# A change to a kernel

A Trainium2 kernel in raw Bass. Each change is traced through the code before it is run; then its result is given, and at the end why.

## The inputs

The reference program's inputs, by name, type and shape:

~~~text
x: float32 [4, 512, 512]
ctx_1024: float32 [4, 512, 256]
mask_BxS2_bf1: bool [4, 512]
L0_xattn_Wq: float32 [128, 256]
L0_xattn_bq: float32 [128]
L0_xattn_Wk: float32 [128, 256]
L0_xattn_bk: float32 [128]
L0_ffn_gate_w: float32 [8, 512]
L0_ffn_expert_fc1: float32 [8, 352, 512]
L0_ffn_expert_fc2: float32 [8, 352, 512]
L0_ffn_expert_proj: float32 [8, 512, 352]
L0_ffn_shared_fc1: float32 [1408, 512]
L0_ffn_shared_fc2: float32 [1408, 512]
L0_ffn_shared_proj: float32 [512, 1408]
L0_ffn_shared_gate_w: float32 [1, 512]
L1_xattn_Wq: float32 [512, 2048]
L1_xattn_Wk: float32 [256, 1024]
L1_xattn_Wv: float32 [256, 1024]
L1_xattn_Wo: float32 [2048, 512]
L1_ffn_SU_ug: float32 [512]
L1_ffn_SU_dp: float32 [2048]
L1_ffn_Wscale_ug: float32 [4096]
L1_ffn_Wscale_dp: float32 [512]
L1_ffn_W_up: float32 [2048, 512]
L1_ffn_W_gate: float32 [2048, 512]
L1_ffn_W_down: float32 [512, 2048]
~~~

## The kernel

This version passes the check below. Parts that the changes do not touch are left out, as marked.

~~~python
from contextlib import ExitStack
import numpy as np
import concourse.bass as bass
from concourse import mybir
F32 = mybir.dt.float32
F32R = mybir.dt.float32r
U8 = mybir.dt.uint8
I32 = mybir.dt.int32
ALU = mybir.AluOpType
ACT = mybir.ActivationFunctionType
AX = mybir.AxisListType
P = 128
B, S, C = 4, 512, 512
CV = 256
TOK = B * S
NT = TOK // P
TT = S // P
# ... lines 18 to 20 left out
E, F_MOE, F_SHARED = 8, 352, 1408
# ... lines 22 to 28 left out
SUBS = SLOTS // P
# ... lines 30 to 44 left out
        self.n, self.bank = n, bank
# ... lines 46 to 52 left out
def ln_buffers(sb, sem, xn):
    R = Bag()
    R.xTh, R.xTl = sb("xT_hi", [P, KC, TOK], F32R), sb("xT_lo", [P, KC, TOK], F32R)
    R.stats = sb("ln_stats", [P, NT, 6], F32)
    R.mv = sb("ln_mean_var", [P, NT, 2], F32)
    R.veps = sb("ln_var_eps", [P, NT], F32)
    R.rstd = sb("ln_rstd", [P, NT], F32)
    R.mhalf = sb("ln_minus_half", [P, TT], F32)
    R.xn = xn
    R.chain = sem("ln_chain")
    R.stats_done = sem("ln_stats_done")
    R.pool_chain = sem("ln_pool_chain")
    R.rstd_ready = sem("ln_rstd_ready")
    R.xn_ready = sem("ln_xn_ready")
    R.xn_turned = sem("ln_xn_turned")
    R.hi_ready = sem("ln_hi_ready")
    R.xT_ready = sem("ln_xT_ready")
    return R
def ln_gpsimd(pool, R, shift=None):
    ch = Chain(pool, R.pool_chain)
    ch.link(pool.memset(R.mhalf[:], -0.5))
    def rstd(b):
# ... lines 75 to 78 left out
        if shift is not None:
# ... lines 80 to 84 left out
def ln_vector(dve, R, x, dst, bank, stored=None):
# ... lines 86 to 89 left out
    def norm(t):
# ... lines 91 to 94 left out
        if t >= len(R.xn):
            dve.wait_ge(R.xn_turned, t - len(R.xn) + 1)
            if stored is not None:
# ... lines 98 to 100 left out
    def low(t):
        dve.wait_ge(R.hi_ready, t + 1)
        hi, lo = dst(t)
        dve.tensor_tensor(lo, bank(t)[:].rearrange("p (k n) -> p k n", k=KC), f32(hi),
                          ALU.subtract).then_inc(R.xT_ready, 1)
    return stats, norm, low
def ln_tensor(pe, R, ident, bank):
# ... lines 108 to 118 left out
def program(nc, io):
# ... lines 120 to 125 left out
    with ExitStack() as top:
        x = top.enter_context(nc.sbuf_tensor("x", [P, NT, C], F32))
        ident = top.enter_context(nc.sbuf_tensor("ident", [P, P], F32))
# ... lines 129 to 133 left out
        with ExitStack() as moe:
            sb, _, _ = scope(nc, moe, "route")
# ... lines 136 to 139 left out
            gated_ffn(nc, io, G, "moe", weights=io["shared_w"], down=None, NG=3, GC=4, LAST=3)
# ... lines 141 to 144 left out
        gated_ffn(nc, io, G, "ffn", weights=io["ffn_w"], down=fold_dram, NG=4, GC=4, LAST=4)
# ... lines 146 to 155 left out
def channel_attention(nc, io, G):
    WD_LAG = 2
    with ExitStack() as ctx:
        sb, ps, sem = scope(nc, ctx, "ca")
        first_sem = sem("first")
        R = ln_buffers(sb, sem, xn=[sb(f"xn{i}", [P, C], F32) for i in range(2)])
# ... lines 162 to 189 left out
        M = Bag()
        M.ident_loaded = sem("ident_loaded")
        M.small_loaded = sem("small_loaded")
        M.const_loaded = sem("const_loaded")
        M.w_hi = sem("w_hi")
        M.w_ready = sem("w_ready")
        M.ctx_hi = sem("ctx_hi")
        M.ctx_ready = sem("ctx_ready")
        M.had_ready = sem("had_ready")
        M.qk_done = sem("qk_done")
        M.qk_hi = sem("qk_hi")
        M.qk_ready = sem("qk_ready")
        M.s_done = sem("s_done")
        M.max_ready = sem("max_ready")
        M.exp_done = sem("exp_done")
        M.norm_ready = sem("norm_ready")
        M.a_turned = sem("a_turned")
        M.a_hi = sem("a_hi")
        M.a_ready = sem("a_ready")
        M.x_done = sem("x_done")
        M.x_added = sem("x_added")
        M.chain = sem("chain")
        M.wd_scaled = sem("wd_scaled")
        M.wd_hi = sem("wd_hi")
        M.wd_ready = sem("wd_ready")
        M.wd_done = sem("wd_done")
        M.wd_out = sem("wd_out")
# ... lines 217 to 219 left out
        with nc.Block() as block:
# ... lines 221 to 346 left out
            def _(dve):
                ch = Chain(dve, M.chain)
                stats, norm, low = ln_vector(dve, R, x, xT_tile(R), lambda t: psT)
# ... lines 350 to 390 left out
                for i in range(NT):
# ... lines 392 to 403 left out
                    low(i)
# ... lines 405 to 409 left out
            def _(pe):
                turn_x = ln_tensor(pe, R, ident, lambda t: psT)
# ... lines 412 to 442 left out
                    pe.matmul(psW[:], hadr[:], wdl[n % 2][:], start=False, stop=True).then_inc(M.wd_done, 1)
                def weighted(t):
                    b = t // TT
                    if t % TT == 0:
                        pe.wait_ge(M.a_ready, t + TT)
                    pe.wait_ge(R.xT_ready, t + 1)
                    if t >= 1:
                        pe.wait_ge(M.x_added, t)
                    tok = slice(t * P, (t + 1) * P)
                    for k in range(KC):
                        last = product(pe, psX[:], (R.xTh[:, k, tok], R.xTl[:, k, tok]),
                                       (Ah[b % 2][:, k, :], Al[b % 2][:, k, :]), k == 0, k == KC - 1)
                    last.then_inc(M.x_done, 1)
                pe.wait_ge(M.w_ready, 1)
                qk(0)
                scores(0)
                scores(1)
                pe.wait_ge(M.ident_loaded, 16)
                for i in range(NT + TT):
                    b, tt = divmod(i, TT)
                    if i < NT:
                        turn(i)
                        if i >= 1:
                            pe.wait_ge(R.xT_ready, i)
                        turn_x(i)
                        if i + 2 < NT:
                            scores(i + 2)
                    if 0 <= i - WD_LAG < NF:
                        wd(i - WD_LAG)
                    if i >= TT:
                        weighted(i - TT)
                    if tt == 0 and b + 1 < B:
                        qk(b + 1)
def gated_ffn(nc, io, G, name, weights, down, NG, GC, LAST):
    moe = name == "moe"
    XN = 4 if moe else 2
    STEPS = B * GC
    COUNT_STEP = 7
    LINKS = 2
    with ExitStack() as ctx:
        sb, ps, sem = scope(nc, ctx, name)
        x, ident = G.x, G.ident
        raw = [sb(f"w_raw{j}", [P, WSLICE], F32) for j in range(GC)]
        whi = [sb(f"w_hi{j}", [P, WSLICE], F32R) for j in range(GC)]
        wlo = [sb(f"w_lo{j}", [P, WSLICE], F32R) for j in range(GC)]
        act_out = [sb(f"silu{i}", [P, S], F32) for i in range(2)]
        hhi = [sb(f"hidden_hi{i}", [P, S], F32R) for i in range(2)]
        hlo = [sb(f"hidden_lo{i}", [P, S], F32R) for i in range(2)]
        psG = [ps(f"ps_gate{i}") for i in range(2)]
        psU = [ps(f"ps_up{i}") for i in range(2)]
# ... lines 493 to 499 stand in the diff
        M.gate_done = sem("gate_done")
        M.up_done = sem("up_done")
        M.silu_done = sem("silu_done")
        M.hidden_steps = sem("hidden_steps")
        M.hidden_ready = sem("hidden_ready")
        M.hidden_free = sem("hidden_free")
        M.y_added = sem("y_added")
        M.const_loaded = sem("const_loaded")
        M.stored = sem("stored")
        M.prep = sem("prep")
        M.prep_pool = sem("prep_pool")
        M.prep_pe = sem("prep_pe")
        M.prep_act = sem("prep_act")
        M.normed = sem("normed")
        M.flown = sem("flown")
        M.rot_done = sem("rot_done")
        M.rot_hi = sem("rot_hi")
        M.rot_ready = sem("rot_ready")
        M.fold_loaded = sem("fold_loaded")
        M.fold_stored = sem("fold_stored")
        M.now_ready = sem("now_ready")
        raw_loaded = [sem(f"raw_loaded{j}") for j in range(GC)]
        raw_parts = 1 if down is None else 2
        if moe:
            gr = sb("router", [P, KC, RG], F32)
            grh, grl = sb("router_hi", [P, KC, RG], F32R), sb("router_lo", [P, KC, RG], F32R)
            consts = sb("route_consts", [P, E * E + E + TILES], F32)
            lower = consts[:, 0:E * E].rearrange("p (a b) -> p a b", a=E)
            fills = consts[:, E * E:E * E + E]
            tiles = consts[:, E * E + E:]
            sums = sb("sums", [P, 2, P], F32)
            sums_r = sb("sums_r", [P, 2, P], F32R)
            lg = sb("logits", [P, NT, RG], F32)
            pr = sb("probs", [P, NT, E], F32)
            sc1 = sb("row_scratch", [P, NT], F32)
            sig = sb("shared_gate", [P, NT], F32)
            beats = sb("beats", [P, NT // 4, E, E], F32)
            ties = sb("ties", [P, NT // 4, E, E], F32)
            rank = sb("rank", [P, NT, E], F32)
            first = [sb(f"is_entry{k}", [P, NT, E], F32) for k in range(2)]
            chosen = sb("chosen", [P, NT, E], F32R)
            slot = sb("slot", [P, NT, E], F32)
            scr = sb("route_scratch", [P, NT, E], F32)
            load = sb("expert_load", [P, E], F32)
            ntile = sb("expert_tiles", [P, E], F32)
            start = sb("expert_start", [P, E], F32)
            end = sb("expert_end", [P, E], F32)
            ge = sb("tile_past", [P, TILES, E], F32)
            te = sb("tile_expert_f", [P, TILES], F32)
            posf = [sb(f"slot_f{k}", [P, NT], F32) for k in range(2)]
            low7 = sb("slot_low", [P, NT], I32)
            high = sb("slot_high", [P, NT], I32)
            place = [sb(f"table_place{k}", [P, NT], I32) for k in range(2)]
            ids = sb("token_ids", [P, NT], I32)
            nothing = sb("zeros", [P, TILES * SUBS], I32)
            xn_stored = [sem(f"xn_stored{i}") for i in range(XN)]
            M.routed = sem("routed")
            M.counted = sem("counted")
            M.route_chain = sem("route_chain")
            M.places_ready = sem("places_ready")
            M.fill_ready = sem("fill_ready")
            M.table_filled = sem("table_filled")
            M.scattered = sem("scattered")
            M.table_loaded = sem("table_loaded")
            FOLD = 32
            fold = [sb(f"fold{i}", [P, NF, FOLD], F32) for i in range(2)]
        else:
            had = sb("h128", [P, P], F32)
            hadr = sb("h128_r", [P, P], F32R)
            half_turned = sb("butterfly", [P, C], F32)
            shift = sb("ln_shift", [P, NT], F32)
            su_ug = sb("su_ug", [P, C], F32)
            tabs = sb("tables", [P, 3, NF], F32)
            scales = sb("scales", [P, 2, NF], F32)
            now = sb("scales_now", [P, 2, GC], F32)
            uTh, uTl = sb("uT_hi", [P, KC, S], F32R), sb("uT_lo", [P, KC, S], F32R)
        def u_tile(t):
            tt = t % TT
# ... lines 578 to 592 stand in the diff
            if NG == 3:
                body(1, GC, "middle")
            else:
                with eng.Fori(1, NG - 1) as g:
                    body(g, GC, "middle")
            body(NG - 1, LAST, "last")
        with nc.Block() as block:
            @block.sync
            def _(sp):
                if moe:
                    sp.dma_start(gr[:], io["router"]).then_inc(M.const_loaded, 16)
                    sp.dma_start(consts[:], io["route_consts"].partition_broadcast(P)).then_inc(M.const_loaded, 16)
                    sp.dma_start(sums[:], io["sums"]).then_inc(M.const_loaded, 16)
                else:
                    sp.dma_start(had[:], io["h128"]).then_inc(M.const_loaded, 16)
                    sp.dma_start(su_ug[:], io["su_ug"].partition_broadcast(P)).then_inc(M.const_loaded, 16)
                    sp.dma_start(tabs[:], io["ffn_tables"]).then_inc(M.const_loaded, 16)
                def load_chunk(g, j):
                    if down is None:
                        sp.dma_start(raw[j][:], weights[g * GC + j]).then_inc(raw_loaded[j], 16)
                    else:
                        sp.dma_start(raw[j][:, 0:2 * C], weights[g * GC + j]).then_inc(raw_loaded[j], 16)
                        sp.dma_start(raw[j][:, 2 * C:], down[g * GC + j]).then_inc(raw_loaded[j], 16)
                for j in range(GC):
                    load_chunk(0, j)
                if moe:
                    for t in range(NT):
                        sp.wait_ge(R.xn_ready, t + 1)
                        sp.dma_start(G.xn_dram[t * P:(t + 1) * P, :], xn[t % XN][:]).then_inc(xn_stored[t % XN], 16)
                def refill(g, gc):
                    for j in range(gc):
                        sp.wait_ge(M.w_ready, ((g - 1) * GC + j + 1) * 3)
                        load_chunk(g, j)
                if NG == 3:
                    refill(1, GC)
                else:
                    with sp.Fori(1, NG - 1) as g:
                        refill(g, GC)
                refill(NG - 1, LAST)
                if moe:
                    for i in range(XN):
                        sp.wait_ge(xn_stored[i], 16 * (NT // XN))
                if not moe:
                    for t in range(NT):
                        sp.wait_ge(M.y_added, NT * (NG - 1) + t + 2)
                        sp.dma_start(io["out"][t // TT, (t % TT) * P:(t % TT + 1) * P, :], x[:, t, :]).then_inc(M.stored, 16)
                    sp.wait_ge(M.stored, 16 * NT)
            @block.gpsimd
            def _(pool):
                rstd = ln_gpsimd(pool, R, None if moe else shift)
                for b in range(B):
                    rstd(b)
                if moe:
# ... lines 646 to 654 left out
                            src = fold[st % 2][:].rearrange("p (a two b) c -> p a two (b c)", two=2, b=1 << st)
                            dst = fold[1 - st % 2][:].rearrange("p (a two b) c -> p a two (b c)", two=2, b=1 << st)
                            pool.tensor_tensor(dst[:, :, 0, :], src[:, :, 0, :], src[:, :, 1, :], ALU.add).then_inc(M.prep_pool, 1)
                            ch.n += 1
                            ch.link(pool.tensor_tensor(dst[:, :, 1, :], src[:, :, 0, :], src[:, :, 1, :], ALU.subtract))
                        pool.dma_start(fold_v[:, :, c], fold[0][:]).then_inc(M.fold_stored, 16)
                    pool.wait_ge(M.fold_stored, 16 * (C // FOLD))
                    pool.iota(ids[:], pattern=[[P, NT]], base=0, channel_multiplier=1).then_inc(M.fill_ready, 1)
                    pool.memset(nothing[:], 0).then_inc(M.fill_ready, 1)
                    pool.wait_ge(M.fill_ready, 2)
                    pool.dma_start(G.table_dram.rearrange("(p n) one -> p (n one)", p=P), nothing[:]).then_inc(M.table_filled, 16)
                    pool.wait_ge(M.table_filled, 16)
                    pool.wait_ge(M.places_ready, 2)
                    for k in range(2):
                        for t in range(NT):
                            pool.indirect_dma_start(
                                out=G.table_dram, out_offset=bass.IndirectOffsetOnAxis(ap=place[k][:, t:t + 1], axis=0),
                                in_=ids[:, t:t + 1], in_offset=None).then_inc(M.scattered, 16)
                    pool.wait_ge(M.scattered, 16 * 2 * NT)
                    pool.dma_start(G.slot_token[:], G.table_dram.rearrange("(p n) one -> p (n one)", p=P)).then_inc(M.table_loaded, 16)
                    pool.wait_ge(M.table_loaded, 16)
            @block.scalar
            def _(act):
                def split_hi(g, j):
                    act.wait_ge(raw_loaded[j], 16 * raw_parts * (g + 1))
                    for part in range(3):
                        c = slice(part * C, (part + 1) * C)
                        act.activation(whi[j][:, c], raw[j][:, c], ACT.Copy).then_inc(M.w_hi, 1)
                high = ln_scalar(act, R, ln_dst, ln_bank)
                def rot_high(n):
                    for half in range(2):
                        act.wait_ge(M.rot_done, 2 * n + half + 1)
                        act.activation(R.xTh[:, 2 * half:2 * half + 2, pair_columns(n)],
                                       rot_bank[half][:].rearrange("p (m n) -> p m n", m=2), ACT.Copy).then_inc(M.rot_hi, 1)
                def high_pair(n):
                    if not moe and n >= 2:
                        act.wait_ge(M.rot_done, 2 * (n - 1))
                    high(2 * n)
                    high(2 * n + 1)
                act.wait_ge(M.const_loaded, 48)
                if moe:
                    act.activation(grh[:], gr[:], ACT.Copy).then_inc(M.prep_act, 1)
                    act.activation(sums_r[:], sums[:], ACT.Copy).then_inc(M.prep_act, 1)
                else:
                    act.activation(hadr[:], had[:], ACT.Copy).then_inc(M.prep_act, 1)
                def norm_pair(n):
                    for t in (2 * n, 2 * n + 1):
                        if t % TT == 0:
                            act.wait_ge(R.rstd_ready, t // TT + 1)
                        if t >= XN:
# ... lines 705 to 722 stand in the diff
                    act.wait_ge(M.prep_pe, b + 1)
                    act.activation(lg[:, t, :], psG[0][:, 0:TT * RG].rearrange("p (t e) -> p t e", t=TT), ACT.Copy).then_inc(M.prep_act, 1)
                    act.wait_ge(M.prep_act, 3 + 2 * b)
                    act.activation(sig[:, t], lg[:, t, E], ACT.Sigmoid).then_inc(M.prep_act, 1)
                def beside(s):
                    if turned_at(s) is not None:
                        high_pair(turned_at(s))
                    if rotated_at(s) is not None:
# ... lines 731 to 737 stand in the diff
                        b, j = divmod(s, gc)
                        if s < gc - (GC - 2):
                            act.wait_ge(M.hidden_free, g * STEPS + s + 1)
                            split_hi(g, GC - 2 + s)
                        if b == B - 1 and j >= 2 and which != "last":
                            act.wait_ge(M.hidden_free, g * STEPS + s + 1)
                            split_hi(g + 1, j - 2)
                        act.wait_ge(M.gate_done, g * STEPS + s + 1)
                        act.wait_ge(M.hidden_ready, g * STEPS + s + 1)
                        if not moe and s == 0:
                            act.wait_ge(M.now_ready, g + 1)
                        ins = act.activation(act_out[s % 2][:], psG[s % 2][:], ACT.Silu, scale=1.0 if moe else now[:, 1, j:j + 1])
                        ins.then_inc(M.silu_done, 1)
                        if which == "first":
                            beside(s)
                        if moe and which == "middle" and s == 1:
                            act.wait_ge(M.prep, 3)
                            act.activation(pr[:], pr[:], ACT.Exp).then_inc(M.prep_act, 1)
                groups(act, body)
            @block.vector
            def _(dve):
                def split_lo(g, j):
                    for part in range(3):
                        c = slice(part * C, (part + 1) * C)
                        dve.wait_ge(M.w_hi, (g * GC + j) * 3 + part + 1)
                        last = dve.tensor_tensor(wlo[j][:, c], raw[j][:, c], f32(whi[j][:, c]), ALU.subtract)
                        last.then_inc(M.w_ready, 1)
                stats, norm, low = ln_vector(dve, R, x, ln_dst, ln_bank, stored=xn_stored if moe else None)
                fly = Chain(dve, M.flown)
                def scale_and_fly(t):
                    dve.wait_ge(M.normed, t + 1)
                    row = xn[t % XN]
                    fly.link(dve.tensor_tensor(row[:], row[:], su_ug[:], ALU.mult))
                    def butterfly(dst, src, view):
                        src, dst = (v[:].rearrange(view, two=2, n=P) for v in (src, dst))
                        dve.tensor_tensor(dst[:, :, 0, :], src[:, :, 0, :], src[:, :, 1, :], ALU.add).then_inc(M.flown, 1)
                        fly.n += 1
                        return dve.tensor_tensor(dst[:, :, 1, :], src[:, :, 0, :], src[:, :, 1, :], ALU.subtract)
                    fly.link(butterfly(half_turned, row, "p (a two n) -> p a two n"))
                    fly.link(butterfly(row, half_turned, "p (two a n) -> p a two n"))
                    dve.sem_inc(R.xn_ready, 1)
                def rot_low(n):
                    for half in range(2):
                        dve.wait_ge(M.rot_hi, 2 * n + half + 1)
                        rows = (slice(None), slice(2 * half, 2 * half + 2), pair_columns(n))
                        dve.tensor_tensor(R.xTl[rows], rot_bank[half][:].rearrange("p (m n) -> p m n", m=2),
                                          f32(R.xTh[rows]), ALU.subtract).then_inc(M.rot_ready, 1)
                for t in range(TT):
                    stats(t)
                ch = Chain(dve, M.prep)
                if moe:
                    dve.wait_ge(M.prep_act, 1)
                    ch.link(dve.tensor_tensor(grl[:], gr[:], f32(grh[:]), ALU.subtract))
                    rt = Chain(dve, M.route_chain)
                    def rank_experts(q):
                        if q == 0:
                            dve.wait_ge(M.prep_act, 3 + 2 * B)
# ... lines 795 to 805 left out
                    def choose():
                        for k in range(2):
                            rt.link(dve.tensor_scalar(first[k][:], rank[:], float(k), None, ALU.is_equal))
                            rt.link(dve.tensor_tensor(scr[:], pr[:], first[k][:], ALU.mult))
                            rt.link(dve.reduce_sum(G.weight[k][:], scr[:], axis=AX.X))
                        dve.tensor_tensor(chosen[:], first[0][:], first[1][:], ALU.add).then_inc(M.routed, 1)
                    def count():
                        dve.wait_ge(M.counted, 1)
                        dve.tensor_copy(slot[:], psG[1][:, 0:NT * E].rearrange("p (t e) -> p t e", t=NT)).then_inc(M.routed, 1)
                        dve.tensor_copy(load[:], psU[1][:, 0:E]).then_inc(M.routed, 1)
                        dve.wait_ge(M.routed, 3)
                    def place_tiles():
                        rt.link(dve.tensor_tensor(beats[:, 0, :, :], load[:].unsqueeze(2).broadcast_to([P, E, E]),
                                                  fills.unsqueeze(1).broadcast_to([P, E, E]), ALU.is_gt))
                        rt.link(dve.reduce_sum(ntile[:], beats[:, 0, :, :], axis=AX.X))
                        rt.link(dve.tensor_tensor(ties[:, 0, :, :], ntile[:].unsqueeze(1).broadcast_to([P, E, E]), lower, ALU.mult))
                        rt.link(dve.reduce_sum(start[:], ties[:, 0, :, :], axis=AX.X))
                        rt.link(dve.tensor_tensor(end[:], start[:], ntile[:], ALU.add))
                        rt.link(dve.tensor_tensor(ge[:], end[:].unsqueeze(1).broadcast_to([P, TILES, E]),
                                                  tiles.unsqueeze(2).broadcast_to([P, TILES, E]), ALU.is_le))
                        rt.link(dve.reduce_sum(te[:], ge[:], axis=AX.X))
                        rt.link(dve.tensor_scalar(G.tile_expert[:], te[:], float(E - 1), None, ALU.min))
                        rt.link(dve.tensor_scalar(start[:], start[:], float(SLOTS), None, ALU.mult))
                        rt.link(dve.tensor_tensor(slot[:], slot[:], start[:].unsqueeze(1).broadcast_to([P, NT, E]), ALU.add))
                    def place_entries(k):
                        rt.link(dve.tensor_tensor(scr[:], slot[:], first[k][:], ALU.mult))
                        rt.link(dve.reduce_sum(posf[k][:], scr[:], axis=AX.X))
                        rt.link(dve.tensor_copy(G.pos[k][:], posf[k][:]))
                        rt.link(dve.tensor_scalar(low7[:], G.pos[k][:], P - 1, None, ALU.bitwise_and))
                        rt.link(dve.tensor_scalar(high[:], G.pos[k][:], P.bit_length() - 1, None, ALU.logical_shift_right))
                        rt.link(dve.tensor_scalar(posf[k][:], low7[:], float(TILES * SUBS), None, ALU.mult))
                        dve.tensor_tensor(place[k][:], posf[k][:], high[:], ALU.add).then_inc(M.places_ready, 1)
                    def route(s):
                        if s == 0:
                            dve.wait_ge(M.prep_act, 2 + 2 * B)
                            ch.link(dve.reduce_max(sc1[:], lg[:, :, 0:E], axis=AX.X))
                            ch.link(dve.tensor_tensor(pr[:], lg[:, :, 0:E], sc1[:].unsqueeze(2).broadcast_to([P, NT, E]), ALU.subtract))
                        if 2 <= s < 6:
                            rank_experts(s - 2)
                        if s == 6:
                            choose()
                        if s == COUNT_STEP:
                            count()
                            place_tiles()
                        if s in (8, 9):
                            place_entries(s - 8)
                else:
                    dve.wait_ge(M.const_loaded, 48)
                    up_s, gate_s = scales[:, 0, :], scales[:, 1, :]
                    ch.link(dve.tensor_tensor(up_s, tabs[:, 0, :], tabs[:, 2, :], ALU.mult))
                    ch.link(dve.tensor_scalar(up_s, up_s, float((C * INTER) ** -0.5), None, ALU.mult))
                    ch.link(dve.tensor_scalar(gate_s, tabs[:, 1, :], float(C ** -0.5), None, ALU.mult))
                    dve.tensor_copy(now[:], scales[:, :, 0:GC]).then_inc(M.now_ready, 1)
                prepare = norm if moe else scale_and_fly
                for t in range(TT):
                    prepare(t)
                    if t >= 1:
                        low(t - 1)
                low(TT - 1)
                split_lo(0, 0)
                if not moe:
                    rot_low(0)
# ... lines 868 to 877 stand in the diff
                            stats(t)
                    if turned_at(s) is not None:
                        low(2 * turned_at(s))
                        low(2 * turned_at(s) + 1)
                    if rotated_at(s) is not None:
                        rot_low(rotated_at(s))
                    if turned_at(s + 1) is not None:
                        prepare(2 * turned_at(s + 1))
                        prepare(2 * turned_at(s + 1) + 1)
                dve.sem_inc(M.hidden_steps, 2 * LINKS)
                dve.sem_inc(M.y_added, 1)
                dve.sem_inc(M.hidden_ready, 2)
                split_lo(0, 1)
                def body(g, gc, which):
                    def add_x(b):
                        dve.wait_ge(M.hidden_free, g * STEPS + (b + 1) * gc + 2)
                        for lt in range(TT):
                            t = TT * b + lt
                            if moe:
                                if lt == 0:
                                    dve.wait_ge(M.prep_act, 4 + 2 * b)
                                ins = dve.scalar_tensor_tensor(out=x[:, t, :], in0=psY[lt][:], scalar=sig[:, t:t + 1],
                                                               in1=x[:, t, :], op0=ALU.mult, op1=ALU.add)
                            else:
                                ins = dve.tensor_tensor(x[:, t, :], psY[lt][:], x[:, t, :], ALU.add)
                            ins.then_inc(M.y_added, 1)
                    for s in range(B * gc):
                        b, j = divmod(s, gc)
                        if s < gc - (GC - 2):
                            split_lo(g, GC - 2 + s)
                        if b == B - 1 and j >= 2 and which != "last":
                            split_lo(g + 1, j - 2)
                        at = g * STEPS + s
                        n = (at + 2) * LINKS
                        hid = act_out[s % 2]
                        dve.wait_ge(M.up_done, at + 1)
                        dve.wait_ge(M.silu_done, at + 1)
                        if moe:
                            ins = dve.tensor_tensor(hid[:], psU[s % 2][:], act_out[s % 2][:], ALU.mult)
                        else:
                            ins = dve.scalar_tensor_tensor(out=hid[:], in0=psU[s % 2][:], scalar=now[:, 0, j:j + 1],
                                                           in1=act_out[s % 2][:], op0=ALU.mult, op1=ALU.mult)
                        ins.then_inc(M.hidden_steps, 1)
                        dve.wait_ge(M.hidden_steps, n + 1)
                        dve.wait_ge(M.hidden_free, at + 1)
                        dve.tensor_copy(hhi[s % 2][:], hid[:]).then_inc(M.hidden_steps, 1)
                        dve.wait_ge(M.hidden_steps, n + LINKS)
                        dve.tensor_tensor(hlo[s % 2][:], hid[:], f32(hhi[s % 2][:]), ALU.subtract).then_inc(M.hidden_ready, 1)
                        if j == 0 and b >= 1:
                            add_x(b - 1)
                        if which == "first":
                            beside(s)
                        if moe and which == "middle":
                            route(s)
                    if not moe and which != "last":
                        dve.tensor_copy(now[:], scales[:, :, bass.ds((g + 1) * GC, GC)]).then_inc(M.now_ready, 1)
                    add_x(B - 1)
                groups(dve, body)
            @block.tensor
            def _(pe):
                turn_x = ln_tensor(pe, R, ident, ln_bank)
                def rotate(n):
                    pe.wait_ge(R.xT_ready, 2 * n + 2)
                    pe.wait_ge(M.prep_act, 1)
                    if n >= 1:
                        pe.wait_ge(M.rot_ready, 2 * n)
                    c = slice(n % 2 * 2 * P, (n % 2 + 1) * 2 * P)
                    for k in range(KC):
                        rows = rot_bank[k // 2][:, k % 2 * 2 * P:(k % 2 + 1) * 2 * P]
                        pe.matmul(rows, hadr[:], uTh[:, k, c], start=True, stop=False)
                        last = pe.matmul(rows, hadr[:], uTl[:, k, c], start=False, stop=True)
                        if k % 2:
                            last.then_inc(M.rot_done, 1)
                def logits(b):
                    pe.wait_ge(M.prep, 1)
                    for t in range(TT):
                        for k in range(KC):
                            tok = slice((TT * b + t) * P, (TT * b + t + 1) * P)
                            last = product(pe, psG[0][:, t * RG:(t + 1) * RG], (R.xTh[:, k, tok], R.xTl[:, k, tok]),
                                           (grh[:, k, :], grl[:, k, :]), k == 0, k == KC - 1)
                    last.then_inc(M.prep_pe, 1)
                if moe:
                    def count_entries(at):
                        pe.wait_ge(M.routed, 1)
                        pe.wait_ge(M.hidden_steps, (at + 2) * LINKS + 1)
                        for d in range(NT):
                            pe.matmul(psG[1][:, d * E:NT * E], sums_r[:, min(d, 1), :],
                                      chosen[:, 0:NT - d, :].rearrange("p t e -> p (t e)"), start=d == 0, stop=d == NT - 1)
                        for t in range(NT):
                            last = pe.matmul(psU[1][:, 0:E], sums_r[:, 1, :], chosen[:, t, :], start=t == 0, stop=t == NT - 1)
                        last.then_inc(M.counted, 1)
                for t in range(TT):
                    turn_x(t)
# ... lines 971 to 979 stand in the diff
                    at = g * STEPS + s
                    if which == "first" and s < STEPS:
                        if j == 0:
                            pe.wait_ge(R.xT_ready if moe else M.rot_ready, TT * (b + 1))
                        if s >= 2:
                            if turned_at(s - 2) is not None:
# ... lines 986 to 993 stand in the diff
                        for k in range(KC):
                            c = slice(o + k * P, o + (k + 1) * P)
                            tok = slice(b * S, (b + 1) * S)
                            last = product(pe, bank[s % 2][:], (whi[j][:, c], wlo[j][:, c]),
                                           (R.xTh[:, k, tok], R.xTl[:, k, tok]), k == 0, k == KC - 1)
                        last.then_inc(done, 1)
                def down_step(g, gc, s):
                    b, j = divmod(s, gc)
                    at = g * STEPS + s
                    pe.wait_ge(M.hidden_ready, at + 3)
                    if j == 0:
                        pe.wait_ge(M.y_added, (g * B + b) * TT + 1)
                    for lt in range(TT):
                        m = slice(lt * P, (lt + 1) * P)
                        last = product(pe, psY[lt][:], (hhi[s % 2][:, m], hlo[s % 2][:, m]),
                                       (whi[j][:, 2 * C:], wlo[j][:, 2 * C:]), j == 0, j == gc - 1)
                    last.then_inc(M.hidden_free, 1)
                def beside(s):
                    pe.wait_ge(M.hidden_steps, (s + 2) * LINKS + 1)
# ... lines 1013 to 1021 stand in the diff
                        if moe and which == "middle" and s == COUNT_STEP + 1:
                            pe.wait_ge(M.routed, 3)
                        if not (which == "last" and s == B * gc - 1):
                            gate_up(g, gc, s + 1, which)
                        if which == "first":
                            beside(s)
# ... lines 1028 to 1033 stand in the diff
    GATE, UP, DOWN = 0, KC * F_MOE, 2 * KC * F_MOE
    widths = [min(P, F_MOE - f * P) for f in range(FCH)]
    with ExitStack() as ctx:
        sb, ps, sem = scope(nc, ctx, "ex")
        ident = G.ident
        raw = [sb(f"w_raw{i}", [P, EW], F32) for i in range(2)]
        whi = [sb(f"w_hi{i}", [P, EW], F32R) for i in range(2)]
        wlo = [sb(f"w_lo{i}", [P, EW], F32R) for i in range(2)]
        rows = [[sb(f"rows{i}_{u}", [P, C], F32) for u in range(SUBS)] for i in range(2)]
        xh = [sb(f"xT_hi{i}", [P, KC, SLOTS], F32R) for i in range(2)]
        xl = [sb(f"xT_lo{i}", [P, KC, SLOTS], F32R) for i in range(2)]
        silu = [sb(f"silu{f}", [P, SLOTS], F32) for f in range(FCH)]
        prod = [sb(f"hidden{f}", [P, SLOTS], F32) for f in range(FCH)]
        hh = [sb(f"hidden_hi{f}", [P, SLOTS], F32R) for f in range(FCH)]
        hl = [sb(f"hidden_lo{f}", [P, SLOTS], F32R) for f in range(FCH)]
        ysb = [sb(f"y{u}", [P, C], F32) for u in range(SUBS)]
        mask8 = sb("mask", [P, B * S], U8)
        psT = [ps(f"ps_t{u}") for u in range(SUBS)]
        psH = [ps(f"ps_h{f}") for f in range(FCH)]
        psY = [ps(f"ps_y{u}") for u in range(SUBS)]
        M = Bag()
        gu_loaded = [sem(f"gate_up_loaded{i}") for i in range(2)]
        down_loaded = [sem(f"down_loaded{i}") for i in range(2)]
        rows_loaded = [sem(f"rows_loaded{i}") for i in range(2)]
        y_stored = [sem(f"y_stored{u}") for u in range(SUBS)]
        M.mask_loaded = sem("mask_loaded")
        M.gu_hi = sem("gate_up_hi")
        M.gu_ready = sem("gate_up_ready")
        M.down_hi = sem("down_hi")
        M.down_ready = sem("down_ready")
        M.turned = sem("turned")
        M.x_hi = sem("x_hi")
        M.x_ready = sem("x_ready")
        M.h_done = sem("h_done")
        M.silu_done = sem("silu_done")
        M.prod_done = sem("prod_done")
        M.hidden_hi = sem("hidden_hi")
        M.hidden_ready = sem("hidden_ready")
        M.y_done = sem("y_done")
        M.y_copied = sem("y_copied")
        def steps(eng, body):
            body(0, 0, "first")
            pairs = (TILES - 2) // 2
            with eng.Fori(0, pairs) as i:
                for q in range(1, 3):
                    body(2 * i + q, q % 2, "middle")
            for j in range(2 * pairs + 1, TILES):
                body(j, j % 2, "last" if j == TILES - 1 else "middle")
        with nc.Block() as block:
            @block.sync
            def _(sp):
# ... lines 1085 to 1101 left out
                def body(j, p, which):
# ... lines 1103 to 1105 left out
                    if which != "first":
# ... lines 1107 to 1122 left out
            def _(act):
# ... lines 1124 to 1135 left out
                def copy_y(j):
                    for u in range(SUBS):
                        act.wait_ge(M.y_done, SUBS * j + u + 1)
                        act.wait_ge(y_stored[u], 16 * (j + 1))
                        act.activation(ysb[u][:], psY[u][:], ACT.Copy).then_inc(M.y_copied, 1)
# ... lines 1141 to 1144 left out
                def body(j, p, which):
# ... lines 1146 to 1149 left out
                    for f, w in enumerate(widths):
                        act.wait_ge(M.h_done, FCH * j + f + 1)
                        if which != "first":
# ... lines 1153 to 1156 left out
                    if which != "first":
# ... lines 1158 to 1163 left out
            def _(dve):
# ... lines 1165 to 1179 left out
                def body(j, p, which):
                    if which != "last":
                        split_gate_up(j + 1, 1 - p)
                    for f, w in enumerate(widths):
                        dve.wait_ge(M.silu_done, FCH * j + f + 1)
                        if which != "first":
# ... lines 1186 to 1189 left out
                    for f, w in enumerate(widths):
                        dve.wait_ge(M.prod_done, FCH * j + f + 1)
                        if which != "first":
# ... lines 1193 to 1203 left out
            def _(pe):
# ... lines 1205 to 1212 left out
                def down(j, p):
# ... lines 1214 to 1216 left out
                    for u in range(SUBS):
                        m = slice(u * P, (u + 1) * P)
                        for f, w in enumerate(widths):
                            c = slice(DOWN + f * C, DOWN + (f + 1) * C)
                            ins = product(pe, psY[u][:], (hh[f][0:w, m], hl[f][0:w, m]),
# ... lines 1222 to 1224 left out
                def body(j, p, which):
                    pe.wait_ge(M.gu_ready, 2 * (j + 1))
                    pe.wait_ge(M.x_ready, SUBS * (j + 1))
                    if which != "first":
# ... lines 1229 to 1238 left out
                    if which != "first":
# ... lines 1240 to 1242 left out
def cross_attention(nc, io, G):
# ... lines 1244 to 1250 left out
    with ExitStack() as ctx:
# ... lines 1252 to 1276 left out
        R = ln_buffers(sb, sem, xn=prob[2:])
# ... lines 1278 to 1281 left out
        M = Bag()
        ctx_loaded = [sem(f"ctx_loaded{i}") for i in range(2)]
        M.qkv_loaded = sem("qkv_loaded")
        M.o_loaded = sem("o_loaded")
        M.qk_hi = sem("qk_hi")
        M.qk_ready = sem("qk_ready")
        M.wv_hi = sem("wv_hi")
        M.wv_ready = sem("wv_ready")
        M.wo_hi = sem("wo_hi")
        M.wo_ready = sem("wo_ready")
        M.ctx_hi = sem("ctx_hi")
        M.ctx_ready = sem("ctx_ready")
        M.proj_done = sem("proj_done")
        M.proj_hi = sem("proj_hi")
        M.proj_ready = sem("proj_ready")
        M.s_done = sem("s_done")
        M.max_ready = sem("max_ready")
        M.exp_done = sem("exp_done")
        M.norm_ready = sem("norm_ready")
        M.p_turned = sem("p_turned")
        M.pt_hi = sem("pt_hi")
        M.pt_ready = sem("pt_ready")
        M.o_done = sem("o_done")
        M.x_added = sem("x_added")
        M.chain = sem("chain")
        M.entry_used = sem("entry_used")
        M.v_turned = sem("v_turned")
        M.v_hi = sem("v_hi")
        M.v_ready = sem("v_ready")
        EARLY = 8
# ... lines 1312 to 1330 left out
        def groups(eng, body):
            body(0, "first")
# ... lines 1333 to 1339 left out
        with nc.Block() as block:
# ... lines 1341 to 1386 left out
            def _(act):
# ... lines 1388 to 1412 left out
                for t in range(NT + 1):
# ... lines 1414 to 1422 left out
                    if t == EARLY:
# ... lines 1424 to 1427 left out
                def body(g, which):
                    for ul, b, h, pair, u, i, left in units(g, which):
                        has_pv = not (which == "first" and ul == 0)
# ... lines 1431 to 1462 left out
                        if ul == 1:
                            if which != "first":
# ... lines 1465 to 1469 left out
            def _(dve):
# ... lines 1471 to 1507 left out
                stats, _, low = ln_vector(dve, R, x, xT_tile(R), ln_bank)
                for i in range(NT + LAG):
# ... lines 1510 to 1526 left out
                    if i >= LAG:
                        low(i - LAG)
                    if i - LAG == EARLY:
# ... lines 1530 to 1536 left out
                def body(g, which):
                    for ul, b, h, pair, u, i, left in units(g, which):
                        nb = (ul + 1) // HPG % B
                        links = 5 + 2 * i
                        has_pv = not (which == "first" and ul == 0)
                        has_output = not (which == "first" and ul < HPG)
# ... lines 1543 to 1587 left out
            def _(pe):
# ... lines 1589 to 1646 left out
                turn_x = ln_tensor(pe, R, ident, ln_bank)
                for t in range(NT):
                    if t >= 4:
                        pe.wait_ge(R.xT_ready, t - 3)
                    turn_x(t)
                    if t == EARLY - 1:
                        pe.wait_ge(R.xT_ready, TT)
# ... lines 1654 to 1656 left out
                pe.wait_ge(R.xT_ready, NT)
# ... lines 1658 to 1660 left out
                def body(g, which):
                    for ul, b, h, pair, u, i, left in units(g, which):
                        nk = (ul + 1) // HPG % 2
                        has_pv = not (which == "first" and ul == 0)
                        has_output = not (which == "first" and ul < HPG)
# ... lines 1666 to 1772 left out
~~~

## The check

Each version is built for the chip and then run in the instruction-level simulator with its race detector on. The run must end, and the outputs must be finite and agree with the reference within bounds. A version can fail by a data race, a semaphore race, a deadlock, NaN or inf, wrong values, a read of memory that it has not written, or a refusal by the build. The simulator fills memory that was never written with NaN and refuses most reads of bytes that still belong to an earlier tile. The race detector takes semaphore waits and drains, with what follows from them, as order. Queue order serves between TensorE's matmuls and transposes, except in the row-tile case below; on another engine it does not order a compute instruction's write after an earlier compute instruction's read, whatever the distance. It also counts as data races, when nothing orders them, two engines on one PSUM bank and 32-partition quadrant, reads included; two matmuls from different row tiles of one tiling mode into one bank and quadrant; and two Pool instructions in which different Q7 cores both read or both write the same 16 partitions, the cores being counted from each operand's start partition. A wait on an engine's compute instruction covers its earlier compute instructions. Most reads of SBUF or PSUM bytes last written under another tensor's name are refused, padding included.

## Change 1, to the kernel above

~~~diff
--- before.py
+++ after.py
@@ -493,7 +493,7 @@
         psY = [ps(f"ps_y{i}") for i in range(TT)]
         xn = [sb(f"xn{i}", [P, C], F32) for i in range(XN)]
         R = ln_buffers(sb, sem, xn=xn)
-        PAIRS, EARLY = NT // 2, 3
+        PAIRS, EARLY = NT // 2, 2
         M = Bag()
         M.w_hi = sem("w_hi")
         M.w_ready = sem("w_ready")
@@ -578,15 +578,17 @@
             return uTh[:, :, tt * P:(tt + 1) * P], uTl[:, :, tt * P:(tt + 1) * P]
         ln_dst = xT_tile(R) if moe else u_tile
         def ln_bank(t):
-            return psY[t % TT] if t < 2 * EARLY else (psG[1], psU[1])[t % 2]
+            if t < 2 * EARLY:
+                return psY[t]
+            return (psG, psU)[t % 2][0 if t // 2 == EARLY else 1]
         rot_bank = (psG[0], psU[0])
         def pair_columns(n):
             return slice(n * 2 * P, (n + 1) * 2 * P)
         def turned_at(s):
-            n = (s - 1) // 2 + EARLY
-            return n if s % 2 and n < PAIRS else None
+            n = (s + 1) // 2 + EARLY
+            return n if (s % 2 or s == 0) and n < PAIRS else None
         def rotated_at(s):
-            n = s // 2 + EARLY - 1
+            n = s // 2 + EARLY
             return n if not moe and s % 2 == 0 and n < PAIRS else None
         def groups(eng, body):
             body(0, GC, "first")
@@ -705,18 +707,17 @@
                             act.wait_ge(R.xn_turned, t - XN + 1)
                         act.activation(xn[t % XN][:], x[:, t, :], ACT.Identity, bias=shift[:, t:t + 1],
                                        scale=R.rstd[:, t:t + 1]).then_inc(M.normed, 1)
-                split_hi(0, 0)
                 if not moe:
                     norm_pair(0)
                 high_pair(0)
                 if not moe:
                     norm_pair(1)
+                split_hi(0, 0)
                 high_pair(1)
                 if not moe:
                     rot_high(0)
                     rot_high(1)
                     norm_pair(2)
-                high_pair(2)
                 split_hi(0, 1)
                 def gates(b):
                     t = slice(TT * b, TT * b + TT)
@@ -731,7 +732,7 @@
                         rot_high(rotated_at(s))
                     if not moe and turned_at(s + 1) is not None:
                         norm_pair(turned_at(s + 1))
-                    if moe and s % GC == 0:
+                    if moe and s % GC == 2:
                         gates(s // GC)
                 def body(g, gc, which):
                     for s in range(B * gc):
@@ -868,10 +869,8 @@
                     rot_low(1)
                 for t in range(TT, 2 * TT):
                     stats(t)
-                for t in range(TT, 2 * EARLY):
+                for t in range(2 * EARLY, 2 * EARLY + 2):
                     prepare(t)
-                for t in range(TT, 2 * EARLY):
-                    low(t)
                 def beside(s):
                     if s < 2:
                         for t in range((s + 2) * TT, (s + 3) * TT):
@@ -971,9 +970,6 @@
                 if not moe:
                     rotate(0)
                     rotate(1)
-                for t in range(TT, 2 * EARLY):
-                    pe.wait_ge(R.xT_ready, t - TT + 1)
-                    turn_x(t)
                 pe.sem_inc(M.hidden_free, 2)
                 def gate_up(g, gc, s, which):
                     b, j = divmod(s % (B * gc), gc)
@@ -986,8 +982,8 @@
                                 pe.wait_ge(R.xT_ready, 2 * turned_at(s - 2) + 2)
                             if rotated_at(s - 2) is not None:
                                 pe.wait_ge(M.rot_ready, 2 * rotated_at(s - 2) + 2)
-                            if moe and (s - 2) % GC == 0:
-                                pe.wait_ge(M.prep_act, 3 + 2 * b)
+                            if moe and (s - 2) % GC == 2:
+                                pe.wait_ge(M.prep_act, 3 + 2 * ((s - 2) // GC))
                     pe.wait_ge(M.w_ready, (g * GC + s // (B * gc) * gc + j + 1) * 3)
                     pe.wait_ge(M.hidden_steps, at * LINKS + 1)
                     for bank, o, done in ((psG, 0, M.gate_done), (psU, C, M.up_done)):
@@ -1013,9 +1009,9 @@
                     if turned_at(s) is not None:
                         turn_x(2 * turned_at(s))
                         turn_x(2 * turned_at(s) + 1)
-                    if rotated_at(s) is not None:
+                    if rotated_at(s) is not None and s > 0:
                         rotate(rotated_at(s))
-                    if moe and s % GC == 0:
+                    if moe and s % GC == 2:
                         logits(s // GC)
                 def body(g, gc, which):
                     for s in range(B * gc):
@@ -1028,6 +1024,8 @@
                         if moe and which == "middle" and s == COUNT_STEP:
                             count_entries(g * STEPS + s)
                         down_step(g, gc, s)
+                        if which == "first" and s == 0 and not moe:
+                            rotate(rotated_at(s))
                 gate_up(0, GC, 0, "first")
                 groups(pe, body)
 def sparse_experts(nc, io, G):
~~~

### Trace

1. Hunks in order.
- `EARLY` goes from 3 to 2, with `PAIRS` = 8.
- `ln_bank`: tiles 0..3 use psY[t], tiles 4 and 5 use psG[0] and psU[0], later tiles use psG[1] and psU[1]. `turned_at` gains s=0. `rotated_at` keeps its values under the new `EARLY`.
- ACT prologue: `split_hi(0, 0)` moves behind `norm_pair(1)`, and `high_pair(2)` goes.
- ACT `gates` moves from s%4==0 to s%4==2.
- DVE prologue: `prepare` of tiles 4 and 5 stays, their `low` goes.
- PE prologue: the turns of tiles 4 and 5 go, with their xT_ready waits.
- `gate_up`: the prep_act wait moves to (s-2)%4==2.
- PE `beside`: no rotate at s=0, and `logits` moves to s%4==2.
- PE `body`: `rotate` follows `down_step(0)` when not moe.

2. Schedule by hand. `turned_at` gives s=0→2, 1→3, 3→4, 5→5, 7→6, 9→7. `rotated_at` gives 0→2, 2→3, up to 10→7. Every pair from 2 to 7 appears once. Pair 2 is prepared by the loop `range(2 * EARLY, 2 * EARLY + 2)`, tiles 4 and 5. `turned_at(s + 1)` never reaches s=0, so nothing is prepared twice. ACT `norm_pair(2)` in the prologue supplies normed 5 and 6 for the non-moe case.

3. Is psG[0]/psU[0] free when tiles 4 and 5 are turned? PE runs gate_up(0), gate_up(1) into banks of index 1, then `pe.wait_ge(M.hidden_steps, (s + 2) * LINKS + 1)`, which is 5. DVE starts that count at 4 and reaches 5 with the product of step 0. That product waited silu_done 1 and reads psU[0] itself. Both banks are free. gate_up(2) then waits xT_ready 2*2+2 = 6, which follows low(5). This closes for both kinds of block.

4. Does `rotate(2)` meet the turned data in the same banks? It waits `R.xT_ready` ≥ 6 and `M.rot_ready` ≥ 4. DVE's low(4) and low(5) each waited hi_ready, so the ACT reads are covered too. gate_up(2) waits rot_ready 6. At s=2 rotate(3) waits xT_ready 8 and rot_ready 6, after hidden_steps 9. gate_up(4), issued in body step 3, waits rot_ready 8, which rotate(3) supplies. gate_up(8) needs 12, supplied by pair 5 at s=6. gate_up(12) needs 16, supplied by pair 7 at s=10. No gap here.

5. Could the late rotate(2) deadlock? ACT at s=0 does silu(0), high_pair(2) (rot_done ≥ 2, from rotate(0)), then rot_high(2). PE reaches rotate(2) after down_step(0), which needs hidden_ready 3. DVE gives that with hlo of step 0, before its `beside(0)`, on initial hidden_free 2. DVE then runs low(4), low(5) and rot_low(2). ACT norm_pair(3) needs xn_turned 5 and 6, from turns already issued. Every wait has a source earlier in its engine's order, so no cycle appears.

6. Are uTh columns 0..255 overwritten too early by high(4) and high(5)? `act.wait_ge(M.rot_done, 2 * (n - 1))` gives 2 for n=2, so rotate(0) is complete. For n=3 it gives 4, after rotate(1). For n=4 it gives 6, after rotate(2). Closed.

7. Moved prologue order. `split_hi(0, 0)` waits only on raw_loaded[0], and SP issues that load without waiting on ACT. DVE takes `split_lo(0, 0)` after low(3), needing high_pair(1), which ACT still issues. psY banks 0..3 are, after the turns of tiles 0..3, next written by down_step(0) after PE waited xT_ready 4 (moe) or rot_ready 4 (ffn) in gate_up(0). rot_low(0) and rot_low(1) stand behind low(3) on DVE, and a wait on an engine's compute instruction covers its earlier compute instructions.

8. Moe logits, first trip. At s=2 PE waits hidden_steps 9, which is the product of step 2, so psG[0] is free. `logits(0)` writes psG[0] and raises prep_pe to 1. ACT copies psG[0] into lg, taking prep_act from 2 to 3, then the sigmoid takes it to 4. gate_up(4) has (4-2)%4==2 and waits 3+2*0 = 3. That guards the bank. DVE add_x(0) at s=4 waits prep_act 4, from gates(0) at s=2.

9. Middle trips. logits(1) at s=6 is guarded by gate_up(8) waiting 5. logits(2) at s=10 is guarded by gate_up(12) waiting 7. The tiles read are ready: logits(1) reads tiles 4..7, and gate_up(4) waited xT_ready 8. logits(3) at s=14 reads tiles 12..15, covered by xT_ready 16 at gate_up(12).

10. Last trip: which wait guards logits(3)? Its next writer of psG[0] is gate_up(16), issued in body step 15 through `gate_up(g, gc, s + 1, which)`. For it s-2 = 14 and 14%4 = 2, so the intended wait would be prep_act 9. But that line sits under `if which == "first" and s < STEPS:` with STEPS = 16, and 16 < 16 is false. The wait is not issued.

11. Does another wait on PE order it? Between logits(3) and gate_up(16) the body has only down_step(14). The hunks' line counts leave no hidden line there. down_step(14) waits hidden_ready 14+3 = 17, DVE's hlo of step 14, and has j=2, so no y_added wait. gate_up(16) waits w_ready (0 + 16//16*4 + 0 + 1)*3 = 15 and hidden_steps 16*2+1 = 33.
- w_ready 15 is split_lo(1, 0), which needs split_hi(1, 0). ACT issues that at s=14 before silu(14).
- hidden_steps 33 is DVE's product of step 14, needing silu_done 15. ACT issues gates(3) after silu(14), in `beside(14)`.
- DVE's hlo of step 14 needs hidden_free 15 and nothing from gates(3).

So every wait reaches ACT no later than silu(14). The read `act.activation(lg[:, t, :], psG[0][:, 0:TT * RG]...)` of gates(3) waits prep_pe 4 and is later in ACT's order.

12. Consequence. TensorE's first matmul of gate_up(16) writes psG[0], all partitions, while ScalarE's copy of the last batch's logits from that bank is unordered with it. That is both a write after read with no semaphore and two engines on one bank and quadrant. The Trainium skill's PSUM page states that such pairs must be separated by semaphore per bank and quadrant and that hardware does not arbitrate. The formerly last logits, at s=12, were guarded at gate_up(14), which is below 16. The shift by two steps pushed the guard past the `s < STEPS` limit.

13. Remaining consumers. DVE route(0) waits prep_act 10 = 2+2*4 and add_x(3) waits 4+2*3 = 10, both reached by gates(3). Those orders guard lg and sig, not the bank. No deadlock follows from them, since ACT needs only prep_pe 4.

14. Weighing. The turn and rotate rearrangement closes. The unguarded reuse of psG[0] at the end of the first moe group is missing on every schedule, since no chain of waits contains gates(3) before gate_up(16). down_step(14)'s matmuls stand between them on PE, so the values might often survive, but the race detector goes by order. The forecast is a data race on PSUM bank psG[0] between gate_up(16) and the lg copy of gates(3).

Verdict before the run: it fails with a data race (chance of passing: 3 in 100).

### Result

The version failed with a data race.

~~~text
PsumBankConflict: PSUM bank conflict (core 0): Activation READ(moe_ps_gate0) and the earlier PE WRITE(moe_ps_gate0) both use PSUM bank 0, partitions 0-31, and nothing orders them: the earlier instruction is PE instruction #1274 and engine Activation is only synchronized with PE instructions through #1256.
Prior Instruction I-3813 :  PE Matmult out=[dt.float32@moe_ps_gate0_set:[[512, 128], [1, 512]]] in=[dt.float32r@moe_xT_hi_set+2048:[[8192, 128], [1, 512]], dt.float32r@moe_w_lo0_set+128:[[1536, 128], [1, 128]]] start_tensor_calc=False stop_tensor_calc=False tile_size=(128, 128) tile_position=(0, 0) 
Current Instruction I-2021 : ACT Activation wait:S[moe_prep_pe]>=4 out=[dt.float32@moe_logits_set+120:[[160, 128], [1, 40]]] in=[dt.float32@moe_ps_gate0_set:[[512, 128], [1, 40]], 0, 1, 0] func=ActivationFunctionType.Copy  update:S[moe_prep_act]++1
~~~

## Trying a fix

Steps 10 to 12 found it. PE #1274 writes `moe_ps_gate0` in gate_up(16); Activation's lg copy, `moe_prep_pe` >= 4, is synchronized only through PE #1256, likely the last matmul of logits(3). The repair can supply a prep_act 9 wait outside `s < STEPS`.

~~~diff
--- before.py
+++ after.py
@@ -985,4 +985,6 @@
                             if moe and (s - 2) % GC == 2:
                                 pe.wait_ge(M.prep_act, 3 + 2 * ((s - 2) // GC))
+                    if moe and which == "first" and s == STEPS:
+                        pe.wait_ge(M.prep_act, 1 + 2 * B)
                     pe.wait_ge(M.w_ready, (g * GC + s // (B * gc) * gc + j + 1) * 3)
                     pe.wait_ge(M.hidden_steps, at * LINKS + 1)
~~~

The count 1 + 2 * B is 9, reached by the lg copy of gates(3), so gate_up(16) follows that read. Scalar needs only prep_pe 4 and silu(14) first, both supplied before PE waits, so no cycle arises. The sigmoid's increment to 10 waits for 9 itself. Turn and rotate guards end at gate_up(11) and gate_up(12), below the limit. The remaining risk is a second fault in a left-out line or in the ffn call. Chance of passing: 88 in 100.

The patched version passed the check.

The run confirms that the prep_act wait of 9 before gate_up(16) orders the pair and that no second fault shows in the simulator; the patched version was not run on a chip. It cures the fault. What it gives up is the overlap of gate_up(16) with the copy of gates(3), which was the fault itself. The moves of change 1 stay, and no other printed guard falls past the limit.

## Why change 1 failed

The deciding rule is in the check and on the Trainium skill's PSUM page: two engines on one bank and quadrant need a semaphore between them. That page makes a real overlap `PSUM_COLLISION` with wrong reads, and a write that lands first leaves overwritten logits to be copied. Before the change, the last guard stood at gate_up(14), inside `s < STEPS`, and so ordered the copy ahead of the later write.

The trace in hindsight. Steps 10 to 12 decided it, and the cause is the one reported. Step 3 is ambiguous in "PE runs gate_up(0), gate_up(1) into banks of index 1": with `bank[s % 2]`, gate_up(0) writes psG[0]/psU[0] and gate_up(1) writes index 1. Its conclusion holds, since the product of step 0 waits up_done 1 and silu_done 1. Step 14's "the values might often survive" was a guess; in the run the PE write came before the ACT read. The patched version also supports the closed steps on turns and rotations, in the simulator.

To carry over. When work is moved to a later step of an unrolled group, recompute the step at which its bank guard fires and test it against the guard's own range condition, including the first step of the next group.
